# A change to a kernel

A Trainium2 kernel in Tile for eight cores. Each change is traced through the code before it is run; then its result is given, and at the end why.

## The inputs

From the reference program:

~~~python
kernel_name = 'mk_macaron_d1_jaxref_r4_87b581'
_drawn_inputs = setup_float32
def setup_float32(seed: int=0):
    np.random.seed(seed)
    _w = jnp.asarray
    def _L0_attn_setup():
        import jax, jax.numpy as jnp
        import numpy as np
        EPS = 1e-15
        HEAD_DIM = 32
        PAD_VAL = 1.0
        key = jax.random.key(0)
        k1, k2, k3, k4 = jax.random.split(key, 4)
        B, N, C = (2, 1024, 512)
        s = 1.0 / np.sqrt(C).astype(np.float32)
        x = jax.random.normal(k1, (B, N, C), jnp.float32)
        w_qkv = jax.random.normal(k2, (3 * C, C), jnp.float32) * s
        w_proj = jax.random.normal(k3, (C, C), jnp.float32) * s
        b_proj = jax.random.normal(k4, (C,), jnp.float32) * 0.01
        return {'x': x, 'w_qkv': w_qkv, 'w_proj': w_proj, 'b_proj': b_proj}
    _L0_attn_in = _L0_attn_setup()
    def _L0_ffn_setup():
        import jax, jax.numpy as jnp
        import numpy as np
        GROUP_SIZE = 64
        def ternary_quant(w_fp32, g=GROUP_SIZE):
            w = w_fp32.astype(jnp.bfloat16)
            w_g = w.reshape(-1, g)
            scale = jnp.clip(jnp.mean(jnp.abs(w_g), axis=-1, keepdims=True), 1e-08, None)
            q = jnp.clip(jnp.round(w_g / scale), -1, 1)
            w_hat = (q * scale).reshape(w.shape)
            return w + jax.lax.stop_gradient(w_hat - w)
        def rms_norm(x):
            eps = jnp.finfo(x.dtype).eps.astype(jnp.float32)
            xf = x.astype(jnp.float32)
            inv = jax.lax.rsqrt(jnp.mean(xf * xf, axis=-1, keepdims=True) + eps)
            return (xf * inv).astype(x.dtype)
        key = jax.random.key(0)
        k1, k2, k3 = jax.random.split(key, 3)
        B, S, D = (2, 512, 512)
        H = 4 * D
        x = jax.random.normal(k1, (B, S, D), dtype=jnp.float32).astype(jnp.bfloat16)
        w_gate_up = jax.random.normal(k2, (2 * H, D), dtype=jnp.float32) * 0.02
        w_proj = jax.random.normal(k3, (D, H), dtype=jnp.float32) * 0.02
        return {'x': x, 'w_gate_up': w_gate_up, 'w_proj': w_proj}
    _L0_ffn_in = _L0_ffn_setup()
    _d = {'L0_attn_x': _L0_attn_in['x'], 'L0_attn_w_qkv': _L0_attn_in['w_qkv'], 'L0_attn_w_proj': _L0_attn_in['w_proj'], 'L0_attn_b_proj': _L0_attn_in['b_proj'], 'L0_ffn_w_gate_up': _L0_ffn_in['w_gate_up'], 'L0_ffn_w_proj': _L0_ffn_in['w_proj']}
    _x0 = _d['L0_attn_x']
    _d['L0_attn_x'] = jax.random.normal(jax.random.fold_in(jax.random.key(0), 1), (4, 512, 512), dtype=_x0.dtype)
    del _x0
    return _d
def setup_float32(seed=0):
    import zlib
    import numpy as np
    out = dict(_drawn_inputs(seed))
    spreads = {}
    factors = {'L0_attn_b_proj': 6.522}
    for name, (base, spread) in spreads.items():
        noise = np.random.default_rng([zlib.crc32(name.encode()), seed]).standard_normal(out[name].shape)
        drawn = base * np.exp(spread * noise) if base else spread * noise
        out[name] = jnp.asarray(drawn.astype(out[name].dtype))
    for name, factor in factors.items():
        out[name] = (out[name] * factor).astype(out[name].dtype)
    return out
def setup_inputs():
    return {k: jnp.asarray(v).astype(jnp.bfloat16) for k, v in setup_float32(0).items()}
~~~

## The kernel

This version passes the check below.

~~~python
import numpy as np
import ml_dtypes
from concourse import bass, mybir
from concourse.libnrt import (
    PhysicalAddress,
    get_dma_mask_from_physical,
    logical_to_physical_core_id,
)
BF = mybir.dt.bfloat16
F32 = mybir.dt.float32
ACT = mybir.ActivationFunctionType
ALU = mybir.AluOpType
ENG = mybir.EngineType
TAIL = [(0, 256), (256, 128), (384, 128)]
PIECES = [(0, 1), (1, 2), (2, 4)]
LN_EPS = 1e-5
RMS_EPS = 1.1920928955078125e-07
DEN_EPS = 1e-15
def input_shard_spec():
    return {
        "L0_attn_x": ("core_a", ("core_b", "hbm"), None),
        "L0_ffn_w_gate_up": (("core_a", "core_b", "hbm"), None),
        "L0_ffn_w_proj": (None, ("core_a", "core_b", "hbm")),
        "L0_attn_w_proj": (("core_a", "core_b", "hbm"), None),
    }
def _consts():
    p = np.arange(128)
    ident = np.eye(128, dtype=np.float32)
    blk64 = (p[:, None] // 64 == p[None, :] // 64) / 128.0
    maskh = (p[:, None] // 32 == p[None, :] // 32) * 1.0
    mask4 = (p[:, None] // 32 == np.arange(4)[None, :]) * 1.0
    return np.concatenate([ident, blk64, maskh, mask4], axis=1).astype(ml_dtypes.bfloat16)
def _node_core(arm, rank):
    lg = arm.logical - arm.logical % 8 + rank
    return logical_to_physical_core_id(lg, arm.node_id_4, trn_type="TRN2")
def kernel(tc, ins, outs):
    nc = tc.nc
    x = ins["L0_attn_x"][:, :, :].flatten_outer_dims()
    wgu = ins["L0_ffn_w_gate_up"]
    wpf = ins["L0_ffn_w_proj"]
    wqkv = ins["L0_attn_w_qkv"]
    wpa = ins["L0_attn_w_proj"]
    bpa = ins["L0_attn_b_proj"]
    out = outs[0][:, :, :].flatten_outer_dims()
    consts_d = nc.inline_tensor(_consts(), name="consts_tab")
    PE, VE, SE, PO, SP = nc.tensor, nc.vector, nc.scalar, nc.gpsimd, nc.sync
    sb = tc.tile_pool(name="sb", bufs=1)
    wk = tc.tile_pool(name="wk", bufs=2)
    ps = tc.psum_pool(name="ps", bufs=1)
    with sb as sb, wk as wk, ps as ps, tc.manual_schedule():
        wraw = [sb.tile([128, 512], BF, name=f"wraw{i}") for i in range(4)]
        consts = sb.tile([128, 388], BF, name="consts")
        x0 = [sb.tile([128, 512], BF, name=f"x0_{t}") for t in range(2)]
        wpraw = sb.tile([128, 4, 256], BF, name="wpraw")
        awraw = [sb.tile([128, 512], BF, name=f"awraw{j}") for j in range(2)]
        bias_b = sb.tile([128, 512], BF, name="bias_b")
        SP.dma_start(out=wraw[0][:], in_=wgu[0:128, :])
        SE.dma_start(out=consts[:], in_=consts_d[:, :])
        SP.dma_start(out=x0[0][:], in_=x[0:128, :])
        SE.dma_start(out=x0[1][:], in_=x[128:256, :])
        for i in range(1, 4):
            SP.dma_start(out=wraw[i][:], in_=wgu[128 * i : 128 * (i + 1), :])
        SP.dma_start(out=wpraw[:], in_=wpf.rearrange("(t p) h -> p t h", p=128))
        pid = SP.partition_id()
        SP.dma_start(out=awraw[0][:], in_=wqkv[bass.ds(pid * 128, 128), :])
        SP.dma_start(out=awraw[1][0:64, :], in_=wqkv[bass.ds(pid * 64 + 1024, 64), :])
        SP.dma_start(out=awraw[1][64:128, :], in_=wpa[:, :])
        SP.dma_start(out=bias_b[:], in_=bpa[:].unsqueeze(0).to_broadcast([128, 512]))
        ident = consts[:, 0:128]
        blk64 = consts[:, 128:256]
        maskh = consts[:, 256:384]
        mask4 = consts[:, 384:388]
        gu_g = [sb.tile([128, 8, 4, 128], BF, name=f"gug{c}") for c in range(1, 4)]
        gu_m = [sb.tile([128, 4, 128], BF, name=f"gum{c}") for c in range(1, 4)]
        g0_g = [sb.tile([128, 8, b - a, 128], BF, name=f"g0g{h}") for h, (a, b) in enumerate(PIECES)]
        g0_m = [sb.tile([128, b - a, 128], BF, name=f"g0m{h}") for h, (a, b) in enumerate(PIECES)]
        wp_g = [sb.tile([128, 8, 512], BF, name=f"wpg{u}") for u in range(2)]
        wp_m = [sb.tile([128, 512], BF, name=f"wpm{u}") for u in range(2)]
        aw_g = sb.tile([128, 8, 2, 4, 128], BF, name="awg")
        aw_m = sb.tile([128, 2, 4, 128], BF, name="awm")
        kv_m = [sb.tile([128, 4, 33], BF, name=f"kvm{t}") for t in range(2)]
        kv_p = [sb.tile([128, 3, 4, 33], BF, name=f"kvp{t}") for t in range(2)]
        o_g = [sb.tile([128, 8, 512], BF, name="og0")] + [sb.tile([128, 8, 256], BF, name=f"og1{h}") for h in range(2)]
        warm = sb.tile([128, 512], BF, name="warm")
        ones1 = sb.tile([128, 1], BF, name="ones1")
        mhalf = sb.tile([128, 2], F32, name="mhalf")
        dum = sb.tile([128, 1], F32, name="dum")
        vaug = [[sb.tile([128, 8, 33], BF, name=f"vaug{t}{h}") for h in range(2)] for t in range(2)]
        PO.memset(warm[:], 0.0)
        VE.memset(ones1[:], 1.0)
        VE.memset(mhalf[:], -0.5)
        VE.memset(dum[:], 0.0)
        eps16 = sb.tile([128, 16], F32, name="eps16")
        VE.memset(eps16[:], DEN_EPS)
        for t in range(2):
            for h in range(2):
                PO.memset(vaug[t][h][:, :, 32:33], 1.0)
        SE.activation(dum[:], dum[:], ACT.Silu)
        def mm_bank():
            return ps.tile([128, 512], F32, name="mm", tag="mm", bufs=4)
        def tp_bank():
            return ps.tile([128, 4, 128], BF, name="tp", tag="tp", bufs=2)
        def warm_up(n):
            wb = ps.tile([128, 512], F32, name="big", tag="big", bufs=1)
            for _ in range(n):
                PE.matmul(wb[:], lhsT=warm[:, 0:128], rhs=warm[:], start=True, stop=True)
        shared = [t[:] for t in gu_g + g0_g + wp_g + [aw_g] + kv_p + o_g]
        with tc.collective(replica_groups=[list(range(8))], shared_outs=shared, sems=15) as cc:
            sems = list(cc.sems)
            def gather(dst, src, k):
                inc = cc.remote_dma_broadcast_einops(dst, src, remote_sem=sems[k], repeat="R p f -> S p R f")
                cc.wait_inc(sems[k], inc, acquire=[dst])
            def q_abs(tp, n):
                ab = wk.tile([128, 512], BF, name="q_ab", tag="q_ab", bufs=4)
                SE.activation(ab[:, :n], tp, ACT.Abs, scale=2.0)
                return ab
            def q_sgn(tp, n):
                sg = wk.tile([128, 512], BF, name="q_sg", tag="q_sg", bufs=4)
                SE.activation(sg[:, :n], tp, ACT.Sign)
                return sg
            def q_mean(ab, n):
                S = ps.tile([128, 512], F32, name="big", tag="big", bufs=1)
                PE.matmul(S[:, :n], lhsT=blk64, rhs=ab[:, :n], start=True, stop=True)
                return S
            def q_steps(dst, S, ab, sg, n, pool=False):
                sc = wk.tile([128, 512], BF, name="q_sc", tag="q_sc", bufs=2)
                u = wk.tile([128, 512], BF, name="q_u", tag="q_u", bufs=2)
                v = wk.tile([128, 512], BF, name="q_v", tag="q_v", bufs=2)
                VE.tensor_scalar(sc[:, :n], S[:, :n], 1e-8, None, ALU.max)
                (PO if pool else VE).tensor_tensor(v[:, :n], sg[:, :n], sc[:, :n], ALU.mult)
                if pool:
                    yield
                VE.tensor_tensor(u[:, :n], ab[:, :n], sc[:, :n], ALU.is_gt)
                if pool:
                    yield
                VE.tensor_tensor(dst, u[:, :n], v[:, :n], ALU.mult)
                yield
            def q_fin(*a):
                for _ in q_steps(*a):
                    pass
            def flat(ap):
                return ap.rearrange("p k n -> p (k n)")
            def gu_T(c):
                tp = tp_bank()
                for k in range(4):
                    PE.transpose(tp[:, k], wraw[c][:, 128 * k : 128 * (k + 1)], ident)
                return flat(tp[:])
            def wp_T(u):
                tp = tp_bank()
                for t in range(4):
                    PE.transpose(tp[:, t], wpraw[:, t, 128 * u : 128 * (u + 1)], ident)
                return flat(tp[:])
            def ln_stats(srcs):
                st = wk.tile([128, 2, 6], F32, name="ln_st", tag="ln_st", bufs=4)
                for i, s in enumerate(srcs):
                    VE.bn_stats(st[:, i, :], s)
                return st
            def ln_aggr(st, n):
                mv = wk.tile([128, 2], F32, name="ln_mv", tag="ln_mv", bufs=4)
                VE.bn_aggr(mv[:], st[:, 0:n, :])
                return mv
            def ln_rstd(mv):
                rs = wk.tile([128, 1], F32, name="ln_rs", tag="ln_rs", bufs=4)
                ve = wk.tile([128, 1], F32, name="ln_ve", tag="ln_ve", bufs=4)
                VE.tensor_scalar(ve[:], mv[:, 1:2], LN_EPS, None, ALU.add)
                PO.tensor_tensor(rs[:], ve[:], mhalf[:, 0:1], ALU.pow)
                return rs, ve
            def transpose4(src):
                tp = tp_bank()
                for k in range(4):
                    PE.transpose(tp[:, k], src[:, 128 * k : 128 * (k + 1)], ident)
                return tp
            def gu_w(j, R, k):
                if j == 0:
                    h = min(k, 2)
                    return g0_g[h][:, R, k - h, :], g0_g[h][:, R + 4, k - h, :]
                return gu_g[j - 1][:, R, k, :], gu_g[j - 1][:, R + 4, k, :]
            def wp_w(i):
                j, R = i // 4, i % 4
                return wp_g[j % 2][:, 2 * R + j // 2, :]
            def unit_mm(bank, i, xnT, ks, tok=slice(0, 256), half_w=256, off=0):
                for h in range(2):
                    for k in ks:
                        PE.matmul(
                            bank[:, 256 * h + off : 256 * h + off + half_w],
                            lhsT=gu_w(i // 4, i % 4, k)[h],
                            rhs=xnT[:, k, tok],
                            start=(k == 0 and (h == 0 or len(ks) == 4)),
                            stop=(k == 3),
                            skip_group_check=True,
                        )
            def unit_post(bank, hT_dst, sq_eng=PO):
                sl = wk.tile([128, 256], BF, name="f_sl", tag="f_sl", bufs=3)
                SE.activation(sl[:], bank[:, 0:256], ACT.Silu)
                VE.tensor_tensor(hT_dst, bank[:, 256:512], sl[:], ALU.mult)
                sq = wk.tile([128, 256], BF, name="f_sq", tag="f_sq", bufs=4)
                sq_eng.tensor_tensor(sq[:], hT_dst, hT_dst, ALU.mult)
                return sq
            def rms_inv(ssp, n):
                iv = wk.tile([128, 2], F32, name="f_iv", tag="f_iv", bufs=4)
                inv = wk.tile([128, 2], F32, name="f_inv", tag="f_inv", bufs=4)
                VE.tensor_scalar(iv[:, :n], ssp, 4.0 / 2048.0, 4.0 * RMS_EPS, ALU.mult, ALU.add)
                PO.tensor_tensor(inv[:, :n], iv[:, :n], mhalf[:, :n], ALU.pow)
                return inv
            warm_up(5)
            tps = []
            for h in range(2):
                tp = tp_bank()
                for k in range(2):
                    PE.transpose(tp[:, k], wraw[0][:, 128 * (2 * h + k) : 128 * (2 * h + k + 1)], ident)
                tps.append(flat(tp[:, 0:2, :]))
            abs0 = [q_abs(tps[h], 256) for h in range(2)]
            sg0 = [q_sgn(tps[h], 256) for h in range(2)]
            Sm = [None, None]
            for h in range(2):
                Sm[h] = mm_bank()
                PE.matmul(Sm[h][:, 0:256], lhsT=blk64, rhs=abs0[h][:, 0:256], start=True, stop=True)
            tp1 = gu_T(1)
            a1 = q_abs(tp1, 512), q_sgn(tp1, 512)
            S1 = q_mean(a1[0], 512)
            warm_bank = mm_bank()
            for _ in range(4):
                PE.matmul(warm_bank[:], lhsT=warm[:, 0:128], rhs=warm[:], start=True, stop=True)
            def piece(h, pool=False):
                a, b = PIECES[h]
                cs = slice(128 * (a % 2), 128 * (a % 2) + 128 * (b - a))
                return q_steps(flat(g0_m[h][:]), Sm[a // 2][:, cs], abs0[a // 2][:, cs], sg0[a // 2][:, cs], 128 * (b - a), pool)
            def piece_gather(h):
                gather(g0_g[h][:].rearrange("p R k n -> p R (k n)"), flat(g0_m[h][:]), h)
            st = [ln_stats([x0[t][:]]) for t in range(2)]
            mv = [ln_aggr(st[t], 1) for t in range(2)]
            ve2 = wk.tile([128, 2, 2], F32, name="ve2", tag="ve2", bufs=1)
            for t in range(2):
                VE.tensor_scalar(ve2[:, 0, t : t + 1], mv[t][:, 1:2], LN_EPS, None, ALU.add)
            PO.tensor_tensor(ve2[:, 1, :], ve2[:, 0, :], mhalf[:], ALU.pow)
            for _ in piece(0):
                pass
            piece_gather(0)
            xn = [wk.tile([128, 512], BF, name="ln_xn", tag="ln_xn", bufs=2) for t in range(2)]
            nb = wk.tile([128, 1], F32, name="ln_nb", tag="ln_nb", bufs=1)
            VE.scalar_tensor_tensor(nb[:], mv[1][:, 0:1], -1.0, ve2[:, 1, 1:2], ALU.mult, ALU.mult)
            VE.tensor_scalar(xn[0][:], x0[0][:], mv[0][:, 0:1], ve2[:, 1, 0:1], ALU.subtract, ALU.mult)
            SE.activation(xn[1][:], x0[1][:], ACT.Identity, bias=nb[:], scale=ve2[:, 1, 1:2])
            for _ in piece(1):
                pass
            piece_gather(1)
            xnT1 = sb.tile([128, 4, 256], BF, name="xnT1")
            for t in range(2):
                tpx = transpose4(xn[t])
                SE.activation(xnT1[:, :, 128 * t : 128 * (t + 1)], tpx[:], ACT.Copy)
            p2 = piece(2, True)
            c1 = q_steps(flat(gu_m[0][:]), S1, *a1, 512, True)
            next(p2)
            next(c1)
            next(p2)
            next(p2)
            piece_gather(2)
            next(c1)
            next(c1)
            gather(gu_g[0][:].rearrange("p R k n -> p R (k n)"), flat(gu_m[0][:]), 3)
            def prep_gu(c):
                tp = gu_T(c)
                return q_abs(tp, 512), q_sgn(tp, 512)
            def fin_gu(c, ab, sg):
                S = q_mean(ab, 512)
                q_fin(flat(gu_m[c - 1][:]), S, ab, sg, 512)
                gather(gu_g[c - 1][:].rearrange("p R k n -> p R (k n)"), flat(gu_m[c - 1][:]), c + 2)
            def prep_wp(u):
                tp = wp_T(u)
                return q_abs(tp, 512), q_sgn(tp, 512)
            def fin_wp(u, ab, sg):
                S = q_mean(ab, 512)
                q_fin(wp_m[u][:], S, ab, sg, 512)
                gather(wp_g[u][:], wp_m[u][:], 6 + u)
            def prep_aw():
                for j in range(2):
                    tp = tp_bank()
                    for k in range(4):
                        PE.transpose(tp[:, k], awraw[j][:, 128 * k : 128 * (k + 1)], ident)
                    SE.activation(aw_m[:, j], tp[:], ACT.Copy)
            def fin_aw():
                gather(aw_g[:].rearrange("p R j k n -> p R (j k n)"), aw_m[:].rearrange("p j k n -> p (j k n)"), 8)
            hT1 = sb.tile([128, 16, 256], BF, name="hT1")
            ssp = ps.tile([128, 2], F32, name="ss", tag="ss", bufs=1)
            pend = []
            def ss1(i, sq):
                for t in range(2):
                    PE.matmul(ssp[:, t : t + 1], lhsT=sq[:, 128 * t : 128 * (t + 1)], rhs=ones1[:], start=(i == 0 and t == 0), stop=(i == 15), skip_group_check=True)
            def post1(bank, i):
                pend.append((i, unit_post(bank, hT1[:, i, :], VE if i == 15 else PO)))
                if len(pend) > 3:
                    ss1(*pend.pop(0))
            a2 = prep_gu(2)
            banks = [mm_bank() for _ in range(4)]
            for i in range(4):
                unit_mm(banks[i], i, xnT1, (0,))
            S2 = q_mean(a2[0], 512)
            q_fin(flat(gu_m[1][:]), S2, *a2, 512)
            gather(gu_g[1][:].rearrange("p R k n -> p R (k n)"), flat(gu_m[1][:]), 4)
            for i in range(4):
                unit_mm(banks[i], i, xnT1, (1,))
            a3 = prep_gu(3)
            for i in range(4):
                unit_mm(banks[i], i, xnT1, (2, 3))
                post1(banks[i], i)
            fin_gu(3, *a3)
            w0 = prep_wp(0)
            w1 = []
            nxt = {7: prep_aw, 5: lambda: fin_wp(0, *w0), 6: lambda: w1.extend(prep_wp(1)), 8: lambda: fin_wp(1, *w1), 11: fin_aw}
            for i in range(4, 16):
                b = mm_bank()
                unit_mm(b, i, xnT1, range(4))
                post1(b, i)
                if i in nxt:
                    nxt[i]()
            x1 = [sb.tile([128, 512], BF, name=f"x1_{t}") for t in range(2)]
            x1b = [sb.tile([128, 512], BF, name=f"x1b_{t}") for t in range(2)]
            toks = [slice(128 * t, 128 * (t + 1)) for t in range(2)]
            st0 = wk.tile([128, 2, 6], F32, name="ln_st", tag="ln_st", bufs=4)
            for h in range(2):
                hs = slice(256 * h, 256 * (h + 1))
                op0 = mm_bank()
                for i in range(16):
                    PE.matmul(op0[:, 0:256], lhsT=hT1[:, i, toks[0]], rhs=wp_w(i)[:, hs], start=(i == 0), stop=(i == 15))
                    if h == 0 and i in (4, 8, 13):
                        ss1(*pend.pop(0))
                if h == 0:
                    inv = rms_inv(ssp[:], 2)
                VE.scalar_tensor_tensor(x1[0][:, hs], op0[:, 0:256], inv[:, 0:1], x0[0][:, hs], ALU.mult, ALU.add)
                VE.bn_stats(st0[:, h, :], x1[0][:, hs])
            xc = [wk.tile([128, 512], BF, name="ln_xn", tag="ln_xn", bufs=2) for t in range(2)]
            rst = [None, None]
            ept = [None, None]
            xcT = [sb.tile([128, 4, 128], BF, name=f"xcT{t}") for t in range(2)]
            def attn_ln_eps(t, rs, ve):
                rst[t] = rs
                PO.tensor_tensor(x1b[t][:], x1[t][:], bias_b[:], ALU.add)
                ep = wk.tile([128, 1], F32, name="a_ep", tag="a_ep", bufs=2)
                ept[t] = wk.tile([128, 16], BF, name="a_ept", tag="a_ept", bufs=2)
                PO.tensor_tensor(ep[:], ve[:], rs[:], ALU.mult)
                PO.tensor_scalar(ept[t][:], eps16[:], ep[:], None, ALU.mult)
            def halves_T(src, dst, both):
                tps = [tp_bank(), tp_bank()]
                for h in range(2):
                    for k in range(2):
                        PE.transpose(tps[h][:, k], src[:, 128 * (2 * h + k) : 128 * (2 * h + k + 1)], ident)
                SE.activation(dst[:, 0:2, :], tps[0][:, 0:2], ACT.Copy)
                if both:
                    VE.tensor_copy(dst[:, 2:4, :], tps[1][:, 0:2])
                else:
                    SE.activation(dst[:, 2:4, :], tps[1][:, 0:2], ACT.Copy)
            Ksb = sb.tile([128, 2, 512], BF, name="Ksb")
            qT = sb.tile([128, 2, 4, 128], BF, name="qT")
            kvb = [sb.tile([128, 4, 132], BF, name=f"kvb{t}") for t in range(2)]
            on = [sb.tile([128, 512], BF, name=f"on{t}") for t in range(2)]
            outT = [sb.tile([128, 4, 128], BF, name=f"outT{t}") for t in range(2)]
            x2 = [sb.tile([128, 512], BF, name=f"x2_{t}") for t in range(2)]
            xnT2 = [sb.tile([128, 4, 128], BF, name=f"xnT2_{t}") for t in range(2)]
            kps = {}
            def attn_k(t, ks=(0, 4)):
                if ks[0] == 0:
                    kps[t] = mm_bank()
                kp = kps[t]
                for k in range(*ks):
                    PE.matmul(kp[:], lhsT=xcT[t][:, k, :], rhs=aw_g[:, 4:8, 0, k, :], start=(k == 0), stop=(k == 3))
                if ks[1] == 4:
                    SE.activation(Ksb[:, t, :], kp[:], ACT.Relu, scale=rst[t][:])
            def attn_v(t, h):
                vp = mm_bank()
                for k in range(4):
                    PE.matmul(vp[:, 0:256], lhsT=xcT[t][:, k, :], rhs=aw_g[:, 4 * h : 4 * h + 4, 1, k, 0:64], start=(k == 0), stop=(k == 3))
                vv = vp[:, 0:256].rearrange("p (g e) -> p g e", e=32)
                if h == 0:
                    SE.activation(vaug[t][h][:, :, 0:32], vv, ACT.Copy, scale=rst[t][:])
                    return None
                return lambda: VE.tensor_scalar(vaug[t][h][:, :, 0:32], vv, rst[t][:], None, ALU.mult)
            def attn_kvstate(t):
                kvp = ps.tile([128, 4, 33], F32, name="big", tag="big", bufs=1)
                for g in range(4):
                    for h in range(4):
                        hd = 4 * g + h
                        PE.matmul(kvp[32 * h : 32 * h + 32, g, :], lhsT=Ksb[:, t, 32 * hd : 32 * hd + 32], rhs=vaug[t][hd // 8][:, hd % 8, :], start=True, stop=True, skip_group_check=True, tile_position=(0, 32 * h))
                SE.activation(kv_m[t][:], kvp[:], ACT.Copy)
                for arm in tc.SwitchCoreId([ENG.Pool], n=512):
                    me = arm.logical % 8
                    ph = _node_core(arm, me)
                    tot = 0
                    for d in range(1, 4):
                        q = me - me % 4 + (me + d) % 4
                        pq = _node_core(arm, q)
                        pa = PhysicalAddress.from_phys(pq)
                        m = get_dma_mask_from_physical(ph, pq)
                        cc.remote_dma(kv_p[t][:, d - 1], kv_m[t][:], remote_sem=sems[9 + t], pid=pa.pnc, routing_id=pa.rid, dma_engine_mask=m)
                        tot += bin(get_dma_mask_from_physical(pq, ph)).count("1")
                    cc.wait_inc(sems[9 + t], tot, acquire=[kv_p[t][:]])
            def attn_q(t):
                qp = mm_bank()
                for g in range(4):
                    for k in range(4):
                        PE.matmul(qp[:, 128 * g : 128 * g + 128], lhsT=aw_g[:, g, 0, k, :], rhs=xcT[t][:, k, :], start=(k == 0), stop=(k == 3))
                SE.activation(qT[:, t].rearrange("p g n -> p (g n)"), qp[:], ACT.Relu)
            def attn_state(t):
                s2 = wk.tile([128, 2, 4, 33], BF, name="s2", tag="s2", bufs=2)
                kvc = wk.tile([128, 4, 33], BF, name="kvc", tag="kvc", bufs=2)
                return [
                    lambda: VE.tensor_tensor(s2[:, 0], kv_m[t][:], kv_p[t][:, 0], ALU.add),
                    lambda: VE.tensor_tensor(s2[:, 1], kv_p[t][:, 1], kv_p[t][:, 2], ALU.add),
                    lambda: VE.tensor_tensor(kvc[:], s2[:, 0], s2[:, 1], ALU.add),
                    lambda: VE.tensor_tensor(
                        kvb[t][:, :, 128:132],
                        kvc[:, :, 32:33].to_broadcast([128, 4, 4]),
                        mask4.unsqueeze(1).to_broadcast([128, 4, 4]),
                        ALU.mult,
                    ),
                    lambda: VE.tensor_tensor(
                        kvb[t][:, :, 0:128].rearrange("p g (h e) -> p g h e", h=4),
                        kvc[:, :, 0:32].unsqueeze(2).to_broadcast([128, 4, 4, 32]),
                        maskh.rearrange("p (h e) -> p h e", h=4).unsqueeze(1).to_broadcast([128, 4, 4, 32]),
                        ALU.mult,
                    ),
                ]
            def attn_num(t):
                dnp = ps.tile([128, 16], F32, name="big", tag="big", bufs=1)
                PE.matmul(dnp[:], lhsT=ident, rhs=ept[t][:], start=True, stop=False, skip_group_check=True)
                for g in range(4):
                    PE.matmul(dnp[:, 4 * g : 4 * g + 4], lhsT=qT[:, t, g, :], rhs=kvb[t][:, g, 128:132], start=False, stop=True, skip_group_check=True)
                rc = wk.tile([128, 16], F32, name="a_dn", tag="a_dn", bufs=2)
                VE.reciprocal(rc[:], dnp[:])
                nm = mm_bank()
                for g in range(4):
                    PE.matmul(nm[:, 128 * g : 128 * (g + 1)], lhsT=qT[:, t, g, :], rhs=kvb[t][:, g, 0:128], start=True, stop=True)
                for h in range(2):
                    hs = slice(256 * h, 256 * (h + 1))
                    VE.tensor_tensor(
                        on[t][:, hs].rearrange("p (h e) -> p h e", e=32),
                        nm[:, hs].rearrange("p (h e) -> p h e", e=32),
                        rc[:, 8 * h : 8 * h + 8].unsqueeze(2).to_broadcast([128, 8, 32]),
                        ALU.mult,
                    )
            def out_proj(t, inject):
                pp = mm_bank()
                if inject:
                    PE.matmul(pp[:], lhsT=ident, rhs=x1b[t][:], start=True, stop=False)
                for k in range(4):
                    PE.matmul(pp[:], lhsT=outT[t][:, k, :], rhs=aw_g[:, :, 1, k, 64:128], start=(k == 0 and not inject), stop=(k == 3))
                return pp
            def ln2_stats(t, pp, inject):
                if inject:
                    st = ln_stats([pp[:]])
                    SE.activation(x2[t][:], pp[:], ACT.Copy)
                else:
                    VE.tensor_tensor(x2[t][:], pp[:], x1b[t][:], ALU.add)
                    st = ln_stats([x2[t][:]])
                mv = ln_aggr(st, 1)
                return mv, ln_rstd(mv)[0]
            def ln2_norm(t, mv, rs):
                xn = wk.tile([128, 512], BF, name="ln_xn", tag="ln_xn", bufs=2)
                VE.tensor_scalar(xn[:], x2[t][:], mv[:, 0:1], rs[:], ALU.subtract, ALU.mult)
                return xn
            D1 = [slice(0, 384), slice(384, 512)]
            def down1(bank, h, lo, hi):
                n = D1[h].stop - D1[h].start
                for i in range(lo, hi):
                    PE.matmul(bank[:, 0:n], lhsT=hT1[:, i, toks[1]], rhs=wp_w(i)[:, D1[h]], start=(i == 0), stop=(i == 15))
            st1 = wk.tile([128, 2, 6], F32, name="ln_st", tag="ln_st", bufs=4)
            def x1_half(bank, h):
                hs = D1[h]
                VE.scalar_tensor_tensor(x1[1][:, hs], bank[:, 0 : hs.stop - hs.start], inv[:, 1:2], x0[1][:, hs], ALU.mult, ALU.add)
                return lambda: VE.bn_stats(st1[:, h, :], x1[1][:, hs])
            def center(t, mv):
                VE.tensor_scalar(xc[t][:], x1[t][:], mv[:, 0:1], None, ALU.subtract)
            mv0 = ln_aggr(st0, 2)
            center(0, mv0)
            rs0, ve0 = ln_rstd(mv0)
            attn_ln_eps(0, rs0, ve0)
            b0 = mm_bank()
            down1(b0, 0, 0, 10)
            halves_T(xc[0], xcT[0], True)
            down1(b0, 0, 10, 12)
            attn_k(0)
            attn_v(0, 0)
            attn_v(0, 1)()
            down1(b0, 0, 12, 15)
            attn_kvstate(0)
            down1(b0, 0, 15, 16)
            x1_half(b0, 0)()
            b1 = mm_bank()
            down1(b1, 1, 0, 16)
            sv = attn_state(0)
            sv[0]()
            sv[1]()
            sv[2]()
            bn = x1_half(b1, 1)
            sv[3]()
            bn()
            mv1 = ln_aggr(st1, 2)
            center(1, mv1)
            sv[4]()
            rs1, ve1 = ln_rstd(mv1)
            attn_ln_eps(1, rs1, ve1)
            attn_q(0)
            halves_T(xc[1], xcT[1], False)
            attn_num(0)
            attn_k(1, (0, 3))
            tpo = [tp_bank(), tp_bank()]
            for h in range(2):
                for k in range(2):
                    PE.transpose(tpo[h][:, k], on[0][:, 128 * (2 * h + k) : 128 * (2 * h + k + 1)], ident)
                VE.tensor_copy(outT[0][:, 2 * h : 2 * h + 2, :], tpo[h][:, 0:2])
            attn_k(1, (3, 4))
            attn_v(1, 0)
            st20 = wk.tile([128, 2, 6], F32, name="ln_st", tag="ln_st", bufs=4)
            for h in range(2):
                hs = slice(256 * h, 256 * h + 256)
                pp = mm_bank()
                PE.matmul(pp[:, 0:256], lhsT=ident, rhs=x1b[0][:, hs], start=True, stop=False)
                for k in range(4):
                    PE.matmul(pp[:, 0:256], lhsT=outT[0][:, k, :], rhs=aw_g[:, 4 * h : 4 * h + 4, 1, k, 64:128], start=False, stop=(k == 3))
                VE.bn_stats(st20[:, h, :], pp[:, 0:256])
                SE.activation(x2[0][:, hs], pp[:, 0:256], ACT.Copy)
            mv20 = ln_aggr(st20, 2)
            rs20, _ = ln_rstd(mv20)
            v1b = attn_v(1, 1)
            v1b()
            attn_q(1)
            attn_kvstate(1)
            xn20 = wk.tile([128, 512], BF, name="ln_xn", tag="ln_xn", bufs=2)
            for h in range(2):
                hs = slice(256 * h, 256 * h + 256)
                VE.tensor_scalar(xn20[:, hs], x2[0][:, hs], mv20[:, 0:1], rs20[:], ALU.subtract, ALU.mult)
            halves_T(xn20, xnT2[0], True)
            def send(pieces):
                for arm in tc.SwitchCoreId([ENG.Pool], n=512):
                    me = arm.logical % 8
                    ph = _node_core(arm, me)
                    p0 = _node_core(arm, 0)
                    pa = PhysicalAddress.from_phys(p0)
                    for buf, sem in pieces:
                        if me:
                            cc.remote_dma(buf[:, me], buf[:, 0], remote_sem=sem, pid=pa.pnc, routing_id=pa.rid, dma_engine_mask=get_dma_mask_from_physical(ph, p0))
                        else:
                            tot = sum(bin(get_dma_mask_from_physical(_node_core(arm, q), p0)).count("1") for q in range(1, 8))
                            cc.wait_inc(sem, tot, acquire=[buf[:, 1:8]])
            def store(dst, src):
                with tc.If(pid == 0):
                    for a in range(2):
                        SP.dma_start(out=dst[:, a], in_=src[:, 4 * a : 4 * a + 4, :])
            outv = out.rearrange("(a t b p) f -> t p a b f", a=2, t=2, b=4)
            def gu2(t):
                hT = sb.tile([128, 16, 128], BF, name=f"hT2_{t}")
                ssp = ps.tile([128, 1], F32, name="ss", tag="ss", bufs=1)
                pend = []
                def ss(i, sq):
                    for a in range(2):
                        PE.matmul(ssp[:], lhsT=sq[:, 128 * a : 128 * (a + 1)], rhs=ones1[:], start=(i + a == 0), stop=(i + a == 15), skip_group_check=True)
                for i in range(0, 16, 2):
                    if t == 0:
                        if i == 4:
                            sv = attn_state(1)
                            for f in sv:
                                f()
                        if i == 8:
                            attn_num(1)
                        if i == 12:
                            halves_T(on[1], outT[1], False)
                        if i == 14:
                            pp1 = out_proj(1, False)
                    b = mm_bank()
                    for a in range(2):
                        unit_mm(b, i + a, xnT2[t], range(4), tok=slice(0, 128), half_w=128, off=128 * a)
                    pend.append((i, unit_post(b, hT[:, i : i + 2, :].rearrange("p a n -> p (a n)"), VE if i == 14 else PO)))
                    if len(pend) > 2:
                        ss(*pend.pop(0))
                if t == 0:
                    xn21.append(ln2_stats(1, pp1, False))
                return hT, ssp, pend, ss
            xn21 = []
            hT, ssp, pend, ss = gu2(0)
            op = mm_bank()
            for i in range(16):
                PE.matmul(op[:], lhsT=hT[:, i, :], rhs=wp_w(i), start=(i == 0), stop=(i == 15))
                if i in (5, 9):
                    ss(*pend.pop(0))
                if i == 13:
                    halves_T(ln2_norm(1, *xn21[0]), xnT2[1], True)
            inv = rms_inv(ssp[:], 1)
            VE.scalar_tensor_tensor(o_g[0][:, 0], op[:], inv[:, 0:1], x2[0][:], ALU.mult, ALU.add)
            send([(o_g[0][:], sems[11])])
            store(outv[0], o_g[0][:])
            hT, ssp, pend, ss = gu2(1)
            op = [mm_bank() for _ in TAIL]
            parts = []
            for h, (c, n) in enumerate(TAIL):
                hs = slice(c, c + n)
                for i in range(16):
                    PE.matmul(op[h][:, 0:n], lhsT=hT[:, i, :], rhs=wp_w(i)[:, hs], start=(i == 0), stop=(i == 15))
                    if (h, i) in ((0, 8), (0, 13)):
                        ss(*pend.pop(0))
                if h == 0:
                    inv = rms_inv(ssp[:], 1)
                og = o_g[1 + c // 256]
                part = og[:, :, c % 256 : c % 256 + n]
                VE.scalar_tensor_tensor(part[:, 0], op[h][:, 0:n], inv[:, 0:1], x2[1][:, hs], ALU.mult, ALU.add)
                parts.append((part, sems[12 + h]))
            send(parts)
            for h in range(2):
                store(outv[1][:, :, :, 256 * h : 256 * h + 256], o_g[1 + h][:])
~~~

## The check

Each version is built for the chip and then run in the instruction-level simulator with its race detector on. The run must end, and the outputs must be finite and agree with the reference within bounds. A version can fail by a data race, a semaphore race, a deadlock, NaN or inf, wrong values, a read of memory that it has not written, or a refusal by the build. The simulator fills memory that was never written with NaN and refuses most reads of bytes that still belong to an earlier tile. Tile gives a tile its slot at its first write; tiles of one tag take their slots in the order in which the code first writes them, while other ready work may be reordered; a deadlock over slots is found when the kernel is built. The race detector takes semaphore waits and drains, with what follows from them, as order. Queue order serves between TensorE's matmuls and transposes, except in the row-tile case below; on another engine it does not order a compute instruction's write after an earlier compute instruction's read, whatever the distance. It also counts as data races, when nothing orders them, two engines on one PSUM bank and 32-partition quadrant, reads included; two matmuls from different row tiles of one tiling mode into one bank and quadrant; and two Pool instructions in which different Q7 cores both read or both write the same 16 partitions, the cores being counted from each operand's start partition. A wait on an engine's compute instruction covers its earlier compute instructions. Most reads of SBUF or PSUM bytes last written under another tensor's name are refused, padding included.

## Change 1, to the kernel above

~~~diff
--- before.py
+++ after.py
@@ -1,5 +1,3 @@
-import numpy as np
-import ml_dtypes
 from concourse import bass, mybir
 from concourse.libnrt import (
     PhysicalAddress,
@@ -23,13 +21,6 @@
         "L0_ffn_w_proj": (None, ("core_a", "core_b", "hbm")),
         "L0_attn_w_proj": (("core_a", "core_b", "hbm"), None),
     }
-def _consts():
-    p = np.arange(128)
-    ident = np.eye(128, dtype=np.float32)
-    blk64 = (p[:, None] // 64 == p[None, :] // 64) / 128.0
-    maskh = (p[:, None] // 32 == p[None, :] // 32) * 1.0
-    mask4 = (p[:, None] // 32 == np.arange(4)[None, :]) * 1.0
-    return np.concatenate([ident, blk64, maskh, mask4], axis=1).astype(ml_dtypes.bfloat16)
 def _node_core(arm, rank):
     lg = arm.logical - arm.logical % 8 + rank
     return logical_to_physical_core_id(lg, arm.node_id_4, trn_type="TRN2")
@@ -42,22 +33,19 @@
     wpa = ins["L0_attn_w_proj"]
     bpa = ins["L0_attn_b_proj"]
     out = outs[0][:, :, :].flatten_outer_dims()
-    consts_d = nc.inline_tensor(_consts(), name="consts_tab")
     PE, VE, SE, PO, SP = nc.tensor, nc.vector, nc.scalar, nc.gpsimd, nc.sync
     sb = tc.tile_pool(name="sb", bufs=1)
     wk = tc.tile_pool(name="wk", bufs=2)
     ps = tc.psum_pool(name="ps", bufs=1)
     with sb as sb, wk as wk, ps as ps, tc.manual_schedule():
         wraw = [sb.tile([128, 512], BF, name=f"wraw{i}") for i in range(4)]
-        consts = sb.tile([128, 388], BF, name="consts")
         x0 = [sb.tile([128, 512], BF, name=f"x0_{t}") for t in range(2)]
         wpraw = sb.tile([128, 4, 256], BF, name="wpraw")
         awraw = [sb.tile([128, 512], BF, name=f"awraw{j}") for j in range(2)]
         bias_b = sb.tile([128, 512], BF, name="bias_b")
+        SP.dma_start(out=x0[0][:], in_=x[0:128, :])
         SP.dma_start(out=wraw[0][:], in_=wgu[0:128, :])
-        SE.dma_start(out=consts[:], in_=consts_d[:, :])
-        SP.dma_start(out=x0[0][:], in_=x[0:128, :])
-        SE.dma_start(out=x0[1][:], in_=x[128:256, :])
+        SP.dma_start(out=x0[1][:], in_=x[128:256, :])
         for i in range(1, 4):
             SP.dma_start(out=wraw[i][:], in_=wgu[128 * i : 128 * (i + 1), :])
         SP.dma_start(out=wpraw[:], in_=wpf.rearrange("(t p) h -> p t h", p=128))
@@ -66,10 +54,6 @@
         SP.dma_start(out=awraw[1][0:64, :], in_=wqkv[bass.ds(pid * 64 + 1024, 64), :])
         SP.dma_start(out=awraw[1][64:128, :], in_=wpa[:, :])
         SP.dma_start(out=bias_b[:], in_=bpa[:].unsqueeze(0).to_broadcast([128, 512]))
-        ident = consts[:, 0:128]
-        blk64 = consts[:, 128:256]
-        maskh = consts[:, 256:384]
-        mask4 = consts[:, 384:388]
         gu_g = [sb.tile([128, 8, 4, 128], BF, name=f"gug{c}") for c in range(1, 4)]
         gu_m = [sb.tile([128, 4, 128], BF, name=f"gum{c}") for c in range(1, 4)]
         g0_g = [sb.tile([128, 8, b - a, 128], BF, name=f"g0g{h}") for h, (a, b) in enumerate(PIECES)]
@@ -86,15 +70,28 @@
         mhalf = sb.tile([128, 2], F32, name="mhalf")
         dum = sb.tile([128, 1], F32, name="dum")
         vaug = [[sb.tile([128, 8, 33], BF, name=f"vaug{t}{h}") for h in range(2)] for t in range(2)]
-        PO.memset(warm[:], 0.0)
+        ident_t = sb.tile([128, 128], BF, name="ident")
+        blk64_t = sb.tile([128, 128], BF, name="blk64")
+        maskh_t = sb.tile([128, 128], BF, name="maskh")
+        ident, blk64, maskh = ident_t[:], blk64_t[:], maskh_t[:]
+        mask4 = maskh.rearrange("p (h e) -> p h e", e=32)[:, :, 0]
+        eps16 = sb.tile([128, 16], F32, name="eps16")
+        VE.memset(dum[:], 0.0)
+        VE.memset(warm[:], 0.0)
+        PO.memset(ident, 1.0)
+        PO.affine_select(out=ident, in_=ident, pattern=[[-1, 128]], compare_op=ALU.is_equal, fill=0.0, base=0, channel_multiplier=1)
+        VE.memset(blk64, 0.0)
+        for h in range(2):
+            VE.memset(blk64_t[64 * h : 64 * h + 64, 64 * h : 64 * h + 64], 1.0 / 128.0)
+        VE.memset(mhalf[:], -0.5)
         VE.memset(ones1[:], 1.0)
-        VE.memset(mhalf[:], -0.5)
-        VE.memset(dum[:], 0.0)
-        eps16 = sb.tile([128, 16], F32, name="eps16")
         VE.memset(eps16[:], DEN_EPS)
+        VE.memset(maskh, 0.0)
+        for h in range(4):
+            VE.memset(maskh_t[32 * h : 32 * h + 32, 32 * h : 32 * h + 32], 1.0)
         for t in range(2):
             for h in range(2):
-                PO.memset(vaug[t][h][:, :, 32:33], 1.0)
+                VE.memset(vaug[t][h][:, :, 32:33], 1.0)
         SE.activation(dum[:], dum[:], ACT.Silu)
         def mm_bank():
             return ps.tile([128, 512], F32, name="mm", tag="mm", bufs=4)
@@ -209,17 +206,20 @@
                 for k in range(2):
                     PE.transpose(tp[:, k], wraw[0][:, 128 * (2 * h + k) : 128 * (2 * h + k + 1)], ident)
                 tps.append(flat(tp[:, 0:2, :]))
-            abs0 = [q_abs(tps[h], 256) for h in range(2)]
-            sg0 = [q_sgn(tps[h], 256) for h in range(2)]
+            abs0, sg0 = [], []
+            for h in range(2):
+                abs0.append(q_abs(tps[h], 256))
+                sg0.append(q_sgn(tps[h], 256))
             Sm = [None, None]
             for h in range(2):
                 Sm[h] = mm_bank()
                 PE.matmul(Sm[h][:, 0:256], lhsT=blk64, rhs=abs0[h][:, 0:256], start=True, stop=True)
             tp1 = gu_T(1)
             a1 = q_abs(tp1, 512), q_sgn(tp1, 512)
+            warm_bank = mm_bank()
+            PE.matmul(warm_bank[:], lhsT=warm[:, 0:128], rhs=warm[:], start=True, stop=True)
             S1 = q_mean(a1[0], 512)
-            warm_bank = mm_bank()
-            for _ in range(4):
+            for _ in range(2):
                 PE.matmul(warm_bank[:], lhsT=warm[:, 0:128], rhs=warm[:], start=True, stop=True)
             def piece(h, pool=False):
                 a, b = PIECES[h]
@@ -228,35 +228,33 @@
             def piece_gather(h):
                 gather(g0_g[h][:].rearrange("p R k n -> p R (k n)"), flat(g0_m[h][:]), h)
             st = [ln_stats([x0[t][:]]) for t in range(2)]
+            for _ in piece(0):
+                pass
+            piece_gather(0)
             mv = [ln_aggr(st[t], 1) for t in range(2)]
             ve2 = wk.tile([128, 2, 2], F32, name="ve2", tag="ve2", bufs=1)
             for t in range(2):
                 VE.tensor_scalar(ve2[:, 0, t : t + 1], mv[t][:, 1:2], LN_EPS, None, ALU.add)
             PO.tensor_tensor(ve2[:, 1, :], ve2[:, 0, :], mhalf[:], ALU.pow)
-            for _ in piece(0):
+            for _ in piece(1):
                 pass
-            piece_gather(0)
+            piece_gather(1)
             xn = [wk.tile([128, 512], BF, name="ln_xn", tag="ln_xn", bufs=2) for t in range(2)]
             nb = wk.tile([128, 1], F32, name="ln_nb", tag="ln_nb", bufs=1)
             VE.scalar_tensor_tensor(nb[:], mv[1][:, 0:1], -1.0, ve2[:, 1, 1:2], ALU.mult, ALU.mult)
             VE.tensor_scalar(xn[0][:], x0[0][:], mv[0][:, 0:1], ve2[:, 1, 0:1], ALU.subtract, ALU.mult)
             SE.activation(xn[1][:], x0[1][:], ACT.Identity, bias=nb[:], scale=ve2[:, 1, 1:2])
-            for _ in piece(1):
+            for _ in piece(2):
                 pass
-            piece_gather(1)
+            piece_gather(2)
             xnT1 = sb.tile([128, 4, 256], BF, name="xnT1")
+            tpx = [tp_bank() for _ in range(2)]
             for t in range(2):
-                tpx = transpose4(xn[t])
-                SE.activation(xnT1[:, :, 128 * t : 128 * (t + 1)], tpx[:], ACT.Copy)
-            p2 = piece(2, True)
-            c1 = q_steps(flat(gu_m[0][:]), S1, *a1, 512, True)
-            next(p2)
-            next(c1)
-            next(p2)
-            next(p2)
-            piece_gather(2)
-            next(c1)
-            next(c1)
+                for k in range(4):
+                    PE.transpose(tpx[k // 2][:, 2 * (k % 2) + t], xn[t][:, 128 * k : 128 * (k + 1)], ident)
+            for h in range(2):
+                SE.activation(xnT1[:, 2 * h : 2 * h + 2, :].rearrange("p k n -> p (k n)"), flat(tpx[h][:]), ACT.Copy)
+            q_fin(flat(gu_m[0][:]), S1, *a1, 512)
             gather(gu_g[0][:].rearrange("p R k n -> p R (k n)"), flat(gu_m[0][:]), 3)
             def prep_gu(c):
                 tp = gu_T(c)
~~~

### Trace

1. The hunks, in order.
 - The imports of `numpy` and `ml_dtypes`, `_consts`, `consts_d` and the `consts` tile go.
 - The input DMAs are reordered: `x0[0]` comes before `wraw[0]`, and `x0[1]` moves from the SE queue to SP.
 - The views `ident`, `blk64`, `maskh`, `mask4` become three [128,128] tiles and one strided view. Pool and VectorE fill them. `warm` and the `vaug` ones move to VectorE, and `eps16` moves up.
 - `abs0`/`sg0` interleave (tags `q_ab`, `q_sg`). One warm matmul moves before `q_mean` and two follow it instead of four (tags `mm`, `big`).
 - Pieces 0 and 1 shift around the layer-norm statistics. Piece 2 and the first chunk lose their Pool steps. The token transposes go k-major into two `tp` tiles at once.

2. Does a removed name survive? `np.` and `ml_dtypes` occurred only in `_consts`; later code uses `bass`, `mybir` and plain Python. `consts` was used only by the four slices. `transpose4` remains defined with no caller. Every later use of `ident`, `blk64`, `maskh` takes an AP, and `ident_t[:]` is one. Nothing dangles.

3. Is the identity right? Pool fills `ident` with 1.0, then `affine_select` uses `pattern=[[-1, 128]]`, `base=0`, `channel_multiplier=1`, giving p − j. With `is_equal` against zero the input stays where p = j and elsewhere `fill=0.0` goes in. At p = 0 only j = 0 stays; at p = 127 only j = 127. Even with the sign reversed the diagonal would be the same.
 The select reads and writes in place. Both Pool operands start at partition 0, so core k touches partitions 16k to 16k+15 in both instructions. The Trainium skill's GPSIMD page warns about partitions written by a different core, which does not occur here. All operands are in SBUF, so Pool may access them. Tile tracks the write-then-read on the tile `ident`, and the PE transposes wait on the select.

4. Are the block matrices right? `blk64` is zeroed, then rows 0–63, columns 0–63 and rows 64–127, columns 64–127 get 1/128, exact in bf16; the old table held the same. `maskh` is zeroed, then four 32×32 diagonal blocks get 1.0. Start partitions are 0, 64 and 0, 32, 64, 96, each on a quadrant boundary. All these writes are VectorE to SBUF on one tile each, so the overlapping write pair is a dependency that Tile sees. Every byte of the three tiles is written before its first reader.

5. Is `mask4` still p//32 == h? `maskh.rearrange("p (h e) -> p h e", e=32)[:, :, 0]` picks columns 0, 32, 64, 96: shape [128,4], step 32 elements. Column 32h equals 1 exactly for p//32 = h. In `attn_state` it becomes `unsqueeze(1).to_broadcast([128, 4, 4])`: steps 0 over g and 32 over h, all inside the 128-element row. The values match the old table.

6. Who writes the other moved bytes? `warm` is memset on VectorE before `warm_up(5)`. `vaug[t][h][:, :, 32:33]` is memset over [128,8,1]; columns 0–31 are written later by `attn_v`, so `attn_kvstate` reads 33 written columns. `dum` is memset before the Silu. `mhalf`, `ones1`, `eps16` are all written ahead of their readers. `x0` and `wraw[0]` each still have one DMA, and Tile waits on each individually, so the queue change is only an order change.

7. Do the slots of `tp` (2) close? First writes: `tps[0]` slot 0, `tps[1]` slot 1, `tp1` slot 0, `tpx[0]` slot 1, `tpx[1]` slot 0. `tpx[0]` needs `abs0[1]` and `sg0[1]` finished; `tpx[1]` needs both readers of `tp1`. All four are earlier ACT instructions, and none waits for `tpx`. The first-write order agrees: t = 0, k = 0 writes `tpx[0]`, k = 2 writes `tpx[1]`. Both stay live through t = 1 with no third request. The next one, `gu_T(2)`, follows the two copies. No cycle.

8. Is the new transpose layout right? The tile position is 2(k%2)+t in bank k//2. For k = 3, t = 1 that is `tpx[1]`, block 3, bytes of columns 384–511. The copy for h = 1 writes `xnT1[:, 2:4, :]` flattened: offset 256·1 + 128·1 = 384, i.e. k = 3, token block 1. For k = 0, t = 0, both are 0; for k = 1, t = 0, block 2 and offset 256. Shapes are [128,512] each side. All four blocks per bank are written before the copy. Within one bank several transposes each clear bits but not data, as the PSUM page of the Trainium skill says, and none accumulates, so interleaving t is harmless.

9. Do `mm` and `big` close? First writes on `mm`: `Sm[0]` 0, `Sm[1]` 1, `warm_bank` 2, `banks[0]` 3; `banks[1]`, `banks[2]` and `banks[3]` then take the slots of `Sm[0]`, `Sm[1]` and `warm_bank`, in whichever order these are freed. Pieces 0 and 1 read `Sm[0]`, piece 2 reads `Sm[1]`; all are issued before the banks. On `big`: the warm-up bank, `S1`, then `S2`. `S1` is last read by `q_fin`, issued ahead of `q_mean(a2[0])`. `warm_bank` straddles `S1` but holds another bank.

10. Do pieces still compute the same values? Piece 2 has a = 2: `Sm[1]`, columns 0–255, `abs0[1]`, `sg0[1]`; `g0_m[2]` flattened is 256 wide. The multiply moves to VectorE, SBUF inputs from partition 0. `q_sc`, `q_u`, `q_v` have two slots and the calls are now strictly sequential. Index 1 in tag `q_ab` remains `abs0[1]`, since only the two tags interleave with each other.

11. Can the gathers hang or race? Semaphores 0, 1, 2, 3 serve the same four gathers in the same order, each once, with the same destination. The `pow` on Pool now comes after gather 0. It depends on `x0` statistics only, so even a Pool wait for gather 0 cannot close a cycle: every core sends piece 0 before needing it. `nb` and `xn` read `ve2` written ahead of them in program order.

12. Every suspicion closed. The riskiest new access is the in-place `affine_select` with the `ident` it yields, closed by `channel_multiplier=1` against `pattern=[[-1, 128]]`; next is `tpx[k // 2][:, 2 * (k % 2) + t]`, closed by the offset match in step 8. Constants keep their values and slot sequences stay acyclic, so the forecast is a pass, with small residual doubt about the builder's treatment of the new Pool instruction.

Verdict before the run: it passes the check (chance of passing: 88 in 100).

### Result

The version passed the check.

## Why change 1 passed

A near version deadlocked:

~~~text
concourse.bass_interp.DeadlockException: Deadlock detected!
Tile tp_272 (needed by I-275, InstMatmult from kernel.py::254) is waiting for a slot of tag 'tp' (without tag= or offset=, a tile's tag is its name) of pool 'ps' (bufs=2); all of that tag's slots are held by tp_212, tp_271.
If the tiles on a line above must be live at the same time, raise bufs= for their tag or give some of them another tag.
Core 0, ins I-276, InstMatmult from kernel.py::254 deadlocked waiting for instruction I-275, InstMatmult from kernel.py::254 to start in instruction I-276
[cut]
~~~

From that version to this one:

~~~diff
--- before.py
+++ after.py
@@ -216,8 +216,8 @@
                 PE.matmul(Sm[h][:, 0:256], lhsT=blk64, rhs=abs0[h][:, 0:256], start=True, stop=True)
             tp1 = gu_T(1)
-            ab1 = q_abs(tp1, 512)
+            a1 = q_abs(tp1, 512), q_sgn(tp1, 512)
             warm_bank = mm_bank()
             PE.matmul(warm_bank[:], lhsT=warm[:, 0:128], rhs=warm[:], start=True, stop=True)
-            S1 = q_mean(ab1, 512)
+            S1 = q_mean(a1[0], 512)
             for _ in range(2):
                 PE.matmul(warm_bank[:], lhsT=warm[:, 0:128], rhs=warm[:], start=True, stop=True)
@@ -255,6 +255,4 @@
             for h in range(2):
                 SE.activation(xnT1[:, 2 * h : 2 * h + 2, :].rearrange("p k n -> p (k n)"), flat(tpx[h][:]), ACT.Copy)
-                if h == 0:
-                    a1 = ab1, q_sgn(tp1, 512)
             q_fin(flat(gu_m[0][:]), S1, *a1, 512)
             gather(gu_g[0][:].rearrange("p R k n -> p R (k n)"), flat(gu_m[0][:]), 3)
~~~

The place most likely to break is the two-slot tag `tp` around `tpx = [tp_bank() for _ in range(2)]`. First writes run `tps[0]`, `tps[1]`, `tp1`, `tpx[0]`, `tpx[1]`, so `tpx[1]` takes the slot of `tp1` and needs every reader of `tp1` finished.

Here `a1 = q_abs(tp1, 512), q_sgn(tp1, 512)` puts both readers on ScalarE ahead of the transposes; neither depends on `tpx`. The slot frees and the chain ends.

The near version kept only `q_abs` there and issued `q_sgn(tp1, 512)` after the copy of `tpx[0]`. That copy needs all four transposes into `tpx[0]`. With t outermost, its t = 1 blocks are coded after the t = 0, k = 2 transpose, the first write of `tpx[1]`. On the in-order TensorE queue they stand behind that write, which waits for `tp1`, which waits for the Sign, which waits for the copy. The message fits: `tp_272` waits for tag `tp`, and both slots are held by `tp_212` and `tp_271`, which by the order of first writes are `tp1` and `tpx[0]`. The next matmul, I-276, waits for I-275 to start.

The message shows a slot still held when a later tile of its tag is first written; Tile releases a slot only after every access to its tile.

On a chip. No chip run of this version is shown, and a pass in the simulator leaves that open.

The trace in hindsight. Step 7 decided it: both readers of `tp1` are earlier ScalarE instructions and "none waits for `tpx`". Recounting gives the same slots 0, 1, 0, 1, 0.

The pass settles the doubt of step 12 about the builder's treatment of `affine_select`, and the slot cycles of steps 7 and 9 in the build. Step 11's "even a Pool wait" is a hypothetical it did not need: by the tools' source `cc.wait_inc` holds no engine by default. Step 6's "Tile waits on each individually" rested on Tile's tracking, which the pass bears out.

To carry over. When a change keeps two tiles of a two-slot tag open together, list every reader of the tile whose slot the second takes, and check that none is issued behind an instruction that needs both new tiles' transposes to advance.
